# A change to a kernel

A Trainium2 kernel in raw Bass. Each change is traced through the code before it is run; then its result is given, and at the end why.

## The inputs

From the reference program:

~~~python
kernel_name = 'mk_decoder_preln_d2_seqx_r8_99a5a8'
~~~

The reference program's inputs, by name, type and shape:

~~~text
x: float32 [4, 256, 256]
ctx_2048: float32 [4, 256, 256]
itok_BxS_13_99985: int32 [4, 256]
L0_attn_Wqkv: float32 [256, 768]
L0_attn_Wo: float32 [256, 256]
L0_ffn_Wg: float32 [16, 256]
L0_ffn_W1: float32 [16, 176, 256]
L0_ffn_W3: float32 [16, 176, 256]
L0_ffn_W2: float32 [16, 256, 176]
L0_ffn_Ws1: float32 [352, 256]
L0_ffn_Ws3: float32 [352, 256]
L0_ffn_Ws2: float32 [256, 352]
L1_attn_w_qkv: float32 [768, 256]
L1_attn_w_proj: float32 [256, 256]
L1_ffn_w_gate: float32 [1024, 256]
L1_ffn_w_up: float32 [1024, 256]
L1_ffn_w_down: float32 [256, 1024]
L1_ffn_ln_weight: float32 [1024]
~~~

## The kernel

This version passes the check below. Parts that the changes do not touch are left out, as marked.

~~~python
from contextlib import ExitStack
import numpy as np
import concourse.bass as bass
from concourse import mybir
ALU = mybir.AluOpType
ACT = mybir.ActivationFunctionType
AX = mybir.AxisListType
F32 = mybir.dt.float32
F16 = mybir.dt.float16
BF16 = mybir.dt.bfloat16
I32 = mybir.dt.int32
U32 = mybir.dt.uint32
# ... lines 13 to 15 left out
B, S, D = 4, 256, 256
# ... lines 17 to 25 left out
MOE_TILES = -(-MOE_ROWS // P)
MOE_PAD = MOE_TILES * P
MOE_PAIRS = -(-MOE_TILES // 2)
E1, F1 = 4, 256
HASH_TILES = E1 * F1 // P
HASH_PAIRS = HASH_TILES // 2
# ... lines 32 to 35 left out
FP8_MAX = 448.0
FP8_LEAST = 2.0 ** -6
FP8_ROUND = 1.5 * 2.0 ** 20
MASKED = -1e30
# ... lines 40 to 49 stand in the diff
def slot_of(kind, b):
    return b % 3 if kind == "moe" else (b + 1) % 3
def last_read_of(kind, b):
    if kind == "moe":
        return ("moe", b - 3) if b >= 3 else None
    return ("moe", b + 1) if b < 3 else ("hash", 0)
def pairs_upto(kind, b):
    return MOE_PAIRS * (b + 1) if kind == "moe" else ALL_MOE + HASH_PAIRS * (b + 1)
def tiles_of(n):
    return 1 if n < ALL_MOE and 2 * (n % MOE_PAIRS) + 1 == MOE_TILES else 2
def is_mixed(it):
    return 2 <= it < ITS
W_COLS = KT * MOE_PAD
W_SLICE = W_COLS // B
# ... lines 64 to 70 stand in the diff
    return 0 if is_mixed(it) else 1
def out_bank(it):
    return 2 if it == ITS - 1 else 6
def turn_bank(it):
# ... lines 75 to 81 left out
def gate_bank(n):
    return 4 + n % 2 if n < ALL_MOE else (4, 5, 1)[(n - ALL_MOE) % 3]
def up_bank(n):
    return 5 - n % 2 if n < ALL_MOE else gate_bank(n)
# ... lines 86 to 112 left out
        self.sem, self.per = sem, per
    def at(self, turn, k):
        return turn * self.per + k
def decoder(nc, x, tok, w0, wg, ctxT, w1, w3, w2, tern, lnw, const, ident16, sel0, out):
    ctx = ExitStack()
    with ctx:
        cursor = [-(-nc.sbuf_base // 32) * 32]
        def sb(name, shape, dt, at=None):
            size = int(np.prod(shape[1:])) * {F32: 4, F16: 2, BF16: 2, I32: 4}[dt]
            if at is None:
# ... lines 123 to 127 left out
        def sig(name, per=1):
            return Signal(ctx.enter_context(nc.semaphore(name)), per)
# ... lines 130 to 147 left out
        wh = [sb(f"w{n}h", [P, W_COLS], F16) for n in (1, 3)]
        wl = [sb(f"w{n}l", [P, W_COLS], F16) for n in (1, 3)]
        w2f = sb("w2f", [P, W_COLS], F32)
        stage_at = cursor[0]
        stage = sb("stage", [P, 3, W_SLICE], F32)
# ... lines 153 to 228 left out
        free_at = 4 * -(-W_SLICE // 2)
        assert free_at + 4 * B * KT * D <= 2 * W_COLS
        cs, cq, ce, cm = [sb(name, [P, B, KT, D], F32, at=w_at + n * 2 * W_COLS + free_at)
                          for n, name in enumerate(("cs", "cq", "ce", "cm"))]
# ... lines 233 to 256 left out
        d_w2 = sig("d_w2")
        d_c = sig("d_c")
        d_wqkv = sig("d_wqkv")
# ... lines 260 to 266 stand in the diff
        d_out = sig("d_out", 16)
        k_pool = sig("k_pool")
        k_dve = sig("k_dve")
# ... lines 270 to 297 left out
        mx_ok = sig("mx_ok", 12)
# ... lines 299 to 303 left out
        p_ok = sig("p_ok", 12)
# ... lines 305 to 307 left out
        o_ok = sig("o_ok", 2)
# ... lines 309 to 320 left out
        cw_ok = sig("cw_ok")
        wst_hi = sig("wst_hi", 2)
        wst_lo = sig("wst_lo", 2)
# ... lines 324 to 353 left out
        order = [("head", 0), ("head", 1)]
        for it in range(ITS):
            order += [("router", it - 1)] * (1 <= it <= B)
            order += [("ffn", 0), ("ffn", 1)] * (it == ITS - 1)
            order += [("context", it) if it < B else ("tail", it - B)] + [("head", it + 2)] * (it + 2 < ITS)
        order += [("ffn", 2), ("ffn", 3)]
        ln_turn = {key: n for n, key in enumerate(order)}
        order = [("head", 0)]
        for it in range(ITS):
            order += [("head", it + 1)] * (it + 1 < B) + [("router", it - 1)] * (1 <= it <= B)
            order += [("output", it) if it < B else ("tail", it - B)]
        f_turn = {key: n for n, key in enumerate(order)}
        order = []
        for it in range(ITS):
            order += [("head", it + 1)] * (B <= it + 1 < ITS) + [("context", it) if it < B else ("output", it - B)]
        q_turn = {key: n for n, key in enumerate(order)}
        @block.sync
        def _(sp):
            sp.dma_start(xb[:, 0:1], x_v[:, 0:1]).then_inc(d_x.sem, 16)
            sp.dma_start(cst[:, :], const).then_inc(d_c.sem, 16)
            sp.dma_start(w0s[:, 0:KT * QKV], w0[:, 0:KT * QKV]).then_inc(d_wqkv.sem, 16)
            sp.dma_start(id16[:, :], ident16).then_inc(d_c.sem, 16)
            sp.dma_start(xb[:, 1:B], x_v[:, 1:B]).then_inc(d_rest.sem, 16)
            sp.dma_start(w0s[:, KT * QKV:2048], w0[:, KT * QKV:2048]).then_inc(d_w0.sem, 16)
            sp.dma_start(w0s[:, 2048:2080], wg).then_inc(d_w0.sem, 16)
            sp.dma_start(cs[:, :, :, :], ctxT).then_inc(d_ctx.sem, 16)
# ... lines 380 to 392 stand in the diff
                    sp.wait_ge(tern_q.sem, n)
                sp.dma_start(tstage[:, :], tern[:, n * TERN:(n + 1) * TERN]).then_inc(d_ts.sem, 16)
            sp.wait_ge(xm_ok.sem, B)
            sp.dma_start(cd[:, :, :, :], ctxT).then_inc(d_cd.sem, 16)
            sp.dma_start(lnwb[:, :], lnw[None, :].to_broadcast([P, INNER])).then_inc(d_lnw.sem, 16)
            with sp.Fori(0, B) as b:
                sp.wait_ge(f_add.sem, 2 * b + 2)
                sp.dma_start(out_v[:, bass.ds(b, 1)], xb[:, bass.ds(b, 1)]).then_inc(d_out.sem, 16)
            sp.wait_ge(d_out.sem, 16 * B)
        @block.gpsimd
        def _(g):
            def rsqrt_ln(kind, b):
                ln = ln_turn[kind, b]
                g.wait_ge(moments.sem, ln + 1)
                g.tensor_tensor(ve[:, ln % 2, :], mv[:, ln % 2, :, 1], half[:, 8:10], ALU.add).then_inc(veps.sem, 1)
                g.wait_ge(veps.sem, ln + 1)
                g.tensor_tensor(rstd[:, ln % 2, :], ve[:, ln % 2, :], half[:, 0:2], ALU.pow).then_inc(rstd_ok.sem, 1)
            def split_lo(b, n):
# ... lines 411 to 417 stand in the diff
                step[0] += 1
                ins.then_inc(p_step.sem, 1)
                g.wait_ge(p_step.sem, step[0])
# ... lines 421 to 467 left out
            rsqrt_ln("head", 0)
# ... lines 469 to 472 left out
            g.wait_ge(c_hi.sem, 1)
            g.tensor_tensor(cl[:, :, :, :], cs[:, :, :, :], ch[:, :, :, :], ALU.subtract).then_inc(c_lo.sem, 1)
            rsqrt_ln("head", 1)
# ... lines 476 to 491 stand in the diff
            rsqrt_ln("head", 4)
            rsqrt_ln("router", 2)
            rsqrt_ln("context", 3)
            rsqrt_ln("head", 5)
            rsqrt_ln("router", 3)
            ternary(1)
            rsqrt_ln("tail", 0)
            rsqrt_ln("head", 6)
            ternary(2)
            rsqrt_ln("tail", 1)
            rsqrt_ln("head", 7)
            ternary(3)
            rsqrt_ln("tail", 2)
            rsqrt_ln("ffn", 0)
            g.wait_ge(d_lnw.sem, 16)
            inner_product(0)
            rsqrt_ln("ffn", 1)
            rsqrt_ln("tail", 3)
            inner_product(1)
            rsqrt_ln("ffn", 2)
            inner_product(2)
            inner_product(3)
            rsqrt_ln("ffn", 3)
# ... lines 515 to 517 left out
        def _(pe):
# ... lines 519 to 532 left out
            def three(out_ap, lh, ll, rh, rl):
                terms = [(lh, rh), (lh, rl), (ll, rh)]
                for n, (a, c) in enumerate(terms):
# ... lines 536 to 538 left out
            def unit(n):
                first = 8 * (n // 3)
                return ([first + 2 * i for i in range(4)], P) if n % 3 == 0 else \
                       ([first + 4 * (n % 3 - 1) + 2 * i for i in range(2)], S)
# ... lines 543 to 557 left out
            def scores_max(it, n):
                if it == ITS:
                    return
                qT, kT = qTs[it % 2], kTs[it % 2]
# ... lines 562 to 570 stand in the diff
                    pe.wait_ge(mx_ok.sem, mx_ok.at(it, 2 * (n - 3) + 2))
                elif n < 2 and it:
                    pe.wait_ge(p_ok.sem, p_ok.at(it - 1, 10 + 2 * n))
                elif n == 2 and it:
                    pe.wait_ge(o_ok.sem, o_ok.at(it - 1, 2))
                tiles, width = unit(n)
                qt = 0 if n % 3 == 0 else 1
                first = max_bank(it, n)
                for par in range(2):
                    bank = ps[:, first + par, :].rearrange("p (h k) -> p h k", k=width)
                    pe.matmul(bank[:, :, width - P:width], idb[:, :], mask_qk[:, 0:len(tiles), :],
                              start=True, stop=False, skip_group_check=True)
                for i, h in enumerate(tiles):
                    for par in range(2):
                        r = 64 * par
                        mm = pe.matmul(ps[:, first + par, i * width:(i + 1) * width],
# ... lines 587 to 589 left out
            def maxima_turned(it):
                pe.wait_ge(m_lo.sem, m_lo.at(it, 1))
                if 2 <= it <= B + 1:
                    pe.wait_ge(cw_ok.sem, it - 1)
# ... lines 594 to 597 left out
            def scores_exp(it, n):
                qT, kT = qTs[it % 2], kTs[it % 2]
                back_by = 1 if is_mixed(it) else 2
                if n == 0:
                    pe.wait_ge(m_ok.sem, m_ok.at(it, 1))
                if n >= back_by:
                    pe.wait_ge(p_ok.sem, p_ok.at(it, 2 * (n - back_by) + 2))
                tiles, width = unit(n)
                kt, q0 = (1, P) if n % 3 == 0 else (0, 0)
                first = exp_bank(it, n)
                for par in range(2):
                    bank = ps[:, first + par, :].rearrange("p (h q) -> p h q", q=width)
                    pe.matmul(bank[:, :, 0:P], idb[:, :], mask_kq[:, 0:len(tiles), :],
                              start=True, stop=False, skip_group_check=True)
                for i, h in enumerate(tiles):
                    for part in range(2):
                        for par in range(2):
                            r = 64 * par
                            dst = ps[:, first + par, i * width:(i + 1) * width]
# ... lines 617 to 623 left out
            def values(it, grp):
                vt = vts[it % 2]
                at = (grp % 2) * S
                pe.wait_ge(p_ok.sem, p_ok.at(it, 6 * (grp // 2) + 4 + 2 * (grp % 2)))
                if grp == 0 and is_mixed(it) and it <= B:
                    pe.wait_ge(lg_d.sem, it)
                if grp == 2:
                    pe.wait_ge(oT_ok.sem, oT_ok.at(it, 1))
                    if is_mixed(it):
                        pe.wait_ge(o_ok.sem, o_ok.at(it, 1))
# ... lines 634 to 643 left out
            def back(it, h):
                pe.wait_ge(oT_ok.sem, oT_ok.at(it, h + 1))
                if h:
                    pe.wait_ge(o_ok.sem, o_ok.at(it, 1))
                elif not is_mixed(it) and it:
# ... lines 649 to 654 left out
            def first_turn(it):
# ... lines 656 to 661 left out
                if it < B:
                    turn32(y, y_ok.sem, ln_turn["head", it] + 1)
                else:
                    turn16(qh, hq_ok, it - B + 1)
            def project(it, j):
                if it == ITS:
                    return
                if j == 0:
                    pe.wait_ge(f_lo.sem if it < B else q_ev.sem, (f_turn if it < B else q_turn)["head", it] + 1)
# ... lines 671 to 681 left out
                        for kt in range(KT):
                            mm = pe.matmul(ps[:, bank, 0:z - a], lh(kt), wt0[:, kt * QKV + a:kt * QKV + z],
                                           start=(kt == 0), stop=(kt == 1))
# ... lines 685 to 692 stand in the diff
            def router_norm_turned(b):
                turn32(yr, y_ok.sem, ln_turn["router", b] + 1, bank=0)
            def logits(b):
# ... lines 696 to 703 left out
            def gate(n):
                kind, b, p = pair_of(n)
                turn = n - ALL_MOE
# ... lines 707 to 712 stand in the diff
                    pe.wait_ge(xm_ok.sem, B)
                else:
                    pe.wait_ge(e_add.sem, turn - 2)
                if p == 0:
                    pe.wait_ge(f_lo.sem, f_turn["router" if kind == "moe" else "tail", b] + 1)
                first_product(n, 0, gate_bank(n), e_a)
            def up(n):
                kind, b, p = pair_of(n)
                if kind == "moe":
                    if n:
                        pe.wait_ge(e_hc.sem, n)
                    first_product(n, 1, up_bank(n), e_b)
            def first_product(n, which, bank, ready):
                kind, b, p = pair_of(n)
                s = slot_of(kind, b)
                for par in range(tiles_of(n)):
                    for m, (a, c) in enumerate(((0, 0), (0, 1), (1, 0))):
                        for kt in range(KT):
                            w = (wh, wl)[a][which][:, kt * MOE_PAD + (2 * p + par) * P:kt * MOE_PAD + (2 * p + par + 1) * P] \
# ... lines 732 to 734 left out
                mm.then_inc(ready.sem, 1)
            def spread(n):
                kind, b, p = pair_of(n)
# ... lines 738 to 743 stand in the diff
                                   cT[:, b * S:(b + 1) * S], start=True, stop=True)
                mm.then_inc(e_c.sem, 1)
            def down(n):
                kind, b, p = pair_of(n)
                last = tiles_of(n) - 1
                if kind == "moe":
                    pe.wait_ge(e_hc.sem, n + 1)
                    if p == 0 and b:
                        pe.wait_ge(xm_ok.sem, b)
                    bank, first, final = 1, p == 0, n + 1 == pairs_upto(kind, b)
                else:
                    pe.wait_ge(e_hb.sem, n + 1)
                    if n == ALL_MOE:
                        pe.wait_ge(d_cd.sem, 16)
                    bank, first, final = gate_bank(n), True, True
                for par in range(last + 1):
                    w = w2f[:, (2 * p + par) * D:(2 * p + par + 1) * D] if kind == "moe" else cd[:, p, par, :]
                    for j in range(JT):
                        mm = pe.matmul(ps[:, bank, j * D:(j + 1) * D],
                                       hs[:, n % 4, par * S + j * P:par * S + (j + 1) * P], w,
                                       start=(first and par == 0 and j == 0), stop=(final and par == last),
# ... lines 765 to 781 stand in the diff
                if c == 0:
                    pe.wait_ge(fr_ev.sem, b + 1)
                if u == 0:
# ... lines 785 to 795 left out
                elif t == 4:
                    pe.wait_ge(e_add.sem, HASH_PAIRS * B)
# ... lines 798 to 805 left out
            def rounded_turned(b):
                pe.wait_ge(fr_ok.sem, b + 1)
                first = ffn_turn_bank(2 * b)
# ... lines 809 to 813 left out
                for kt in range(KT):
                    for j in range(JT):
                        mm = pe.transpose(bank16(first)[:, kt * S + j * P:kt * S + (j + 1) * P],
# ... lines 817 to 837 left out
            def phase_a(it):
                routes = 1 <= it <= B
# ... lines 840 to 853 left out
                if routes:
# ... lines 855 to 863 left out
                if routes:
# ... lines 865 to 900 left out
                ups(it, 6)
                scores_max(it + 1, 1)
                outs(it, 6)
# ... lines 904 to 909 stand in the diff
                pe.wait_ge(f_lo.sem, f_turn["output", it] + 1)
                if it == 0:
                    pe.wait_ge(w0_lo.sem, 2)
# ... lines 913 to 928 left out
                    for kt in range(KT):
                        mm = pe.matmul(ps[:, 6 + j, kt * D:(kt + 1) * D], yTh[:, kt, j * P:(j + 1) * P],
                                       c8[:, it, kt, :], start=True, stop=True)
# ... lines 932 to 939 stand in the diff
                maxima_turned(it + 1)
                gates(it, 11)
                ups(it, 11)
# ... lines 943 to 946 left out
                outs(it, 13)
            def phase_b1(it):
                b = it - B
# ... lines 950 to 955 stand in the diff
                outs(it, 7)
                scores_max(it + 1, 3)
                gates(it, 8)
# ... lines 959 to 968 left out
                scores_max(it + 1, 4)
                outs(it, 8)
                gates(it, 9)
# ... lines 972 to 979 stand in the diff
                ups(it, 10)
                turn32(yr, y_ok.sem, ln_turn["tail", b] + 1, turn_bank(it))
                outs(it, 10)
# ... lines 983 to 999 left out
            pe.wait_ge(k_dve.sem, 1)
            pe.wait_ge(k_pool.sem, 3)
            for n in range(6):
# ... lines 1003 to 1013 stand in the diff
                phase_b1(it)
            pe.wait_ge(f_lo.sem, 4 * B)
            gates(ITS, 0)
# ... lines 1017 to 1040 left out
        def _(act):
            first_cols = KT * QKV
            def split_hi(kind, b, dst, bank=7):
                act.wait_ge(fT.sem, f_turn[kind, b] + 1)
                act.activation(dst, ps[:, bank, :].rearrange("p (k t) -> p k t", k=KT), ACT.Copy).then_inc(f_hi.sem, 1)
            def quantised(kind, b, bank=7):
                act.wait_ge(q_T.sem, q_turn[kind, b] + 1)
                act.activation(yTh[:, :, :], bank16(bank)[:, 0:KT * S].rearrange("p (k t) -> p k t", k=KT),
                               ACT.Copy).then_inc(q_ev.sem, 1)
            def experts_hi(kind, b, bank):
                older = last_read_of(kind, b)
                if older is not None and older[0] == "moe":
                    act.wait_ge(e_b.sem, pairs_upto(*older))
                elif older is not None:
                    act.wait_ge(e_a.sem, pairs_upto(*older))
                split_hi("router" if kind == "moe" else "tail", b, yah[:, slot_of(kind, b), :, :], bank)
            def stacks(it, j):
# ... lines 1058 to 1062 left out
                act.activation(vts[it % 2][:, j, :, 0:HD], ps[:, 7, 0:D].rearrange("p (h c) -> p h c", h=H), ACT.Copy,
                               scale=1.0 if it < B else scalh[:, it % 2, j:j + 1]).then_inc(v_ok.sem, 1)
                for slot in range(2):
                    act.activation(qst[:, j, :, slot * HD:(slot + 1) * HD], q, ACT.Copy)
                    last = act.activation(kst[:, j, :, 2 * slot * HD:(2 * slot + 1) * HD], k, ACT.Copy)
                last.then_inc(qk_hi.sem, 1)
            def turned_queries(it, u):
# ... lines 1070 to 1072 left out
                act.activation(qTs[it % 2][:, 4 * u:4 * u + 4, :], bank16(6)[:, :].rearrange("p (a t) -> p a t", a=4),
                               ACT.Copy).then_inc(st_a.sem, 1)
            def maxima_high(it):
                act.wait_ge(mx_ok.sem, mx_ok.at(it, 12))
                for j in range(JT):
                    last = act.activation(mtok[:, j, :, 0:H], nmx[:, j, None, :].to_broadcast([P, 2, H]), ACT.Copy)
                last.then_inc(m_hi.sem, 1)
            def maxima_turned(it):
                act.wait_ge(m_T.sem, m_T.at(it, 1))
                act.activation(mT[:, :], bank16(0, BF16)[:, 0:S], ACT.Copy).then_inc(m_ok.sem, 1)
            def exponentials(it, n):
# ... lines 1084 to 1086 left out
                for par in range(2):
                    dst = pk1[n // 3][:, par, :] if n % 3 == 0 else pk0[:, n % 3 - 1, par, :]
                    act.activation(dst, ps[:, exp_bank(it, n) + par, :], ACT.Exp,
                                   scale=float(HD) ** -0.5).then_inc(p_ok.sem, 1)
            def first_turn(it):
                if it < B:
                    split_hi("head", it, yTh[:, :, :])
                elif it < ITS:
                    quantised("head", it)
            def router_exp(b):
                act.wait_ge(lg_d.sem, b + 1)
                act.activation(lex[:, :, :], lgt[:, :, :], ACT.Exp).then_inc(lg_ex.sem, 1)
            def router_turned(b):
# ... lines 1100 to 1110 stand in the diff
                for i, (a, z) in enumerate(zip(cuts, cuts[1:])):
                    if n or i:
                        act.wait_ge(abs_ok.sem, i + (2 * n + 1 if n else 0))
                    act.activation(absj[:, 0:z - a], tstage[:, a:z], ACT.Abs,
                                   accum_out=asum[:, i:i + 1]).then_inc(abs_ok.sem, 1)
            def silu_of(n):
                act.wait_ge(e_a.sem, n + 1)
                if n >= 4:
                    act.wait_ge(e_dn.sem, n - 3)
# ... lines 1120 to 1127 stand in the diff
                               ACT.Copy).then_inc(fr_ev.sem, 1)
            def silu(t, c):
                b, j = divmod(t, 2)
                u = 2 * t + c
# ... lines 1132 to 1139 left out
            def down(t):
                for c in range(2):
                    act.wait_ge(f_qT.sem, f_qT.at(t, c + 1))
                    act.activation(fqT[:, t % 2, 4 * c:4 * c + 4, :],
                                   ps[:, ffn_turn_bank(t) + c, :].rearrange("p (c t) -> p c t", c=4),
                                   ACT.Copy, bias=-ROUND).then_inc(f_ev.sem, 1)
            def phase_a(it):
                routes = 1 <= it <= B
                exponentials(it, 0)
                sil(it, 0)
                if it + 1 < B:
                    first_turn(it + 1)
                if it == ITS - 1:
                    rounded_turned(0)
# ... lines 1154 to 1159 stand in the diff
                exponentials(it, 2)
# ... lines 1161 to 1174 stand in the diff
                exponentials(it, 4)
                sil(it, 4)
                stacks(it + 1, 1)
                exponentials(it, 5)
                if it == ITS - 1:
                    squares(0)
                    down(0)
# ... lines 1182 to 1204 stand in the diff
                if it == 3:
                    magnitudes(1)
                sil(it, 11)
                sil(it, 12)
# ... lines 1209 to 1214 stand in the diff
                    silu(1, 1)
                    rounded_turned(1)
# ... lines 1217 to 1224 stand in the diff
                sil(it, 10)
                experts_hi("hash", b, turn_bank(it))
                if b < 2:
# ... lines 1228 to 1231 left out
            act.activation(w0h[:, 0:first_cols], w0s[:, 0:first_cols], ACT.Copy).then_inc(w0_hi.sem, 1)
            first_turn(0)
            act.wait_ge(d_w0.sem, 32)
            act.activation(w0h[:, first_cols:], w0s[:, first_cols:], ACT.Copy).then_inc(w0_hi.sem, 1)
# ... lines 1236 to 1242 left out
            for it in range(B):
                phase_a(it)
                phase_b0(it)
            for it in range(B, ITS):
                phase_a(it)
                phase_b1(it)
            sil(ITS, 0)
            down(1)
            for k in range(1, HASH_PAIRS):
# ... lines 1252 to 1255 left out
            for t in range(2, 2 * B):
# ... lines 1257 to 1264 left out
                if t > 2:
                    down(t - 1)
            down(2 * B - 1)
        @block.vector
        def _(dve):
            start, count = [0], [0]
            def link(ins):
                count[0] += 1
                ins.then_inc(v_step.sem, 1)
                dve.wait_ge(v_step.sem, start[0] + count[0])
# ... lines 1275 to 1279 left out
            def to_e4m3_part(out16, src, e, m, part):
# ... lines 1281 to 1286 left out
                return TT(out16, e, m, ALU.subtract)
            def moments_of(kind, b):
                ln = ln_turn[kind, b]
                for j in range(JT):
                    last = dve.bn_stats(st[:, ln % 2, j, :], tile_of(b % B, j))
                last.then_inc(stats.sem, 1)
                dve.wait_ge(stats.sem, ln + 1)
                for j in range(JT):
                    last = dve.bn_aggr(mv[:, ln % 2, j, :], st[:, ln % 2, j, :])
                last.then_inc(moments.sem, 1)
            def normalised(kind, b, dst=y, own=True):
                ln = ln_turn[kind, b]
                dve.wait_ge(rstd_ok.sem, ln + 1)
                for j in range(JT):
                    last = TS(dst[:, j, :], tile_of(b % B, j), mv[:, ln % 2, j, 0:1], rstd[:, ln % 2, j:j + 1],
                              ALU.subtract, ALU.mult)
                last.then_inc(y_ok.sem, 1)
                if own:
# ... lines 1305 to 1315 left out
            def token_experts():
# ... lines 1317 to 1323 left out
                TT(toh[:, :, :], tge[:, :, 0:E1], tge[:, :, 1:E1 + 1], ALU.subtract).then_inc(t_ok.sem, 1)
            def first_weights_low(part):
                a, z = ((0, KT * QKV), (KT * QKV, 2080))[part]
                dve.wait_ge(w0_hi.sem, part + 1)
                TT(w0l[:, a:z], w0s[:, a:z], w0h[:, a:z], ALU.subtract).then_inc(w0_lo.sem, 1)
# ... lines 1329 to 1345 left out
            def split_lo(kind, b, dst, high, bank=7):
                dve.wait_ge(f_hi.sem, f_turn[kind, b] + 1)
                TT(dst, ps[:, bank, :].rearrange("p (k t) -> p k t", k=KT), high, ALU.subtract).then_inc(f_lo.sem, 1)
            def experts_lo(kind, b, bank):
                s = slot_of(kind, b)
                split_lo("router" if kind == "moe" else "tail", b, yal[:, s, :, :], yah[:, s, :, :], bank)
# ... lines 1352 to 1363 left out
            def low_parts(it, j):
# ... lines 1365 to 1369 left out
                TT(qst[:, j, :, 2 * HD:3 * HD], q, qst[:, j, :, 0:HD], ALU.subtract)
                TT(kst[:, j, :, HD:2 * HD], k, kst[:, j, :, 0:HD], ALU.subtract).then_inc(qk_st.sem, 1)
# ... lines 1372 to 1377 left out
            def maximum(it, n):
# ... lines 1379 to 1381 left out
                first = 8 * (n // 3) + (4 * (n % 3 - 1) if n % 3 else 0)
                heads, width = (4, P) if n % 3 == 0 else (2, S)
                for par in range(2):
                    dve.tensor_reduce(nmx[:, int(n % 3 > 0), first + par:first + 2 * heads:2],
                                      ps[:, max_bank(it, n) + par, :].rearrange("p (h k) -> p h k", k=width),
                                      AX.X, ALU.max, negate=True).then_inc(mx_ok.sem, 1)
            def maxima_low(it):
# ... lines 1389 to 1391 left out
                for j in range(JT):
                    last = TT(mtok[:, j, :, H:2 * H], nmx[:, j, None, :].to_broadcast([P, 2, H]), mtok[:, j, :, 0:H], ALU.subtract)
# ... lines 1394 to 1397 left out
            def normal(it, h):
# ... lines 1399 to 1406 left out
                last.then_inc(o_ok.sem, 1)
            def first_norm(it):
                if it == ITS:
                    return
                normalised("head", it, y, it >= B)
# ... lines 1412 to 1415 left out
            def first_low(it):
                if it < B:
                    split_lo("head", it, yTl[:, :, :], yTh[:, :, :])
# ... lines 1419 to 1456 left out
            def router_experts(b):
                for j in range(JT):
                    last = TT(cw[:, j, :].rearrange("p (g e) -> p g e", g=4), prob[:, j, :].rearrange("p (g e) -> p g e", g=4),
                              gs[:, j, :, None].to_broadcast([P, 4, 4]), ALU.mult)
                link(last)
                for j in range(JT):
                    last = TT(mk[:, j, 0:E0].rearrange("p (g e) -> p g e", g=4), cw[:, j, :].rearrange("p (g e) -> p g e", g=4),
                              gs1[:, j, :, None].to_broadcast([P, 4, 4]), ALU.add)
                link(last)
                for j in range(JT):
                    last = dve.max(tt[:, j, :], mk[:, j, 0:E0])
                link(last)
                link(dve.tensor_copy(tt[:, :, 4:8], mk[:, :, 16:20]))
                for j in range(JT):
                    last = dve.match_replace(mr[:, j, :], tt[:, j, :], mk[:, j, :], 0.0)
                link(last)
                link(TT(cw[:, :, :], mk[:, :, 0:E0], mr[:, :, 0:E0], ALU.subtract))
                link(dve.tensor_copy(ctk[:, :, 0:E0], cw[:, :, :]))
                TT(ctk[:, :, E0:2 * E0], cw[:, :, :], ctk[:, :, 0:E0], ALU.subtract).then_inc(ctk_ok.sem, 1)
            def times_up(n):
                dve.wait_ge(e_sil.sem, n + 1)
                if n < ALL_MOE:
                    dve.wait_ge(e_b.sem, n + 1)
                w = tiles_of(n) * S
                TT(hs[:, n % 4, 0:w], hs[:, n % 4, 0:w], ps[:, up_bank(n), 0:w], ALU.mult).then_inc(e_hb.sem, 1)
            def times_share(n):
                dve.wait_ge(e_hb.sem, n + 1)
                dve.wait_ge(e_c.sem, n + 1)
                w = tiles_of(n) * S
                TT(hs[:, n % 4, 0:w], hs[:, n % 4, 0:w], ps[:, gate_bank(n), 0:w], ALU.mult).then_inc(e_hc.sem, 1)
            def own_added(n):
                kind, b, p = pair_of(n)
                turn = n - ALL_MOE
                dve.wait_ge(e_dn.sem, n + 1)
                if turn:
                    dve.wait_ge(e_add.sem, turn)
                else:
                    dve.wait_ge(t_ok.sem, 1)
                for j in range(JT):
                    last = dve.scalar_tensor_tensor(tile_of(b, j), ps[:, gate_bank(n), j * D:(j + 1) * D],
                                                    toh[:, 2 * b + j, p:p + 1], tile_of(b, j), ALU.mult, ALU.add)
# ... lines 1498 to 1516 stand in the diff
                    dve.wait_ge(t_scale.sem, 4)
                else:
                    dve.wait_ge(fr_T.sem, b)
                int8(y, [(gg[:, b % 2, 0, :], 2), (gg[:, b % 2, 1, :], 3)], qh, fr_ok)
            def inner(t, c):
                b, j = divmod(t, 2)
# ... lines 1523 to 1525 left out
                cols = slice(c * 512, (c + 1) * 512)
                dve.scalar_tensor_tensor(fh[:, j, cols], ps[:, ffn_banks(t, c)[1], :], gg[:, b % 2, 1, j:j + 1],
                                         fs[:, j, cols], ALU.mult, ALU.mult).then_inc(f_h.sem, 1)
# ... lines 1529 to 1543 left out
            def added(t):
                b, j = divmod(t, 2)
# ... lines 1546 to 1548 left out
            def phase_a(it):
                routes = 1 <= it <= B
                if it == 0:
                    first_weights_low(1)
                if routes:
                    moments_of("router", it - 1)
# ... lines 1555 to 1559 left out
                if routes:
# ... lines 1561 to 1568 left out
                own(it, 0)
                hb(it, 1)
                if routes:
                    experts_lo("moe", it - 1, 0)
                hc(it, 1)
                if routes:
# ... lines 1575 to 1577 left out
                own(it, 1)
# ... lines 1579 to 1586 left out
                if routes:
                    router_groups(it - 1)
                own(it, 2)
                normal(it, 0)
                if it == ITS - 1:
                    moments_of("ffn", 1)
# ... lines 1593 to 1596 left out
                own(it, 3)
# ... lines 1598 to 1600 left out
                hb(it, 4)
                if it == 0:
                    context_rounded(2)
# ... lines 1604 to 1609 stand in the diff
                hb(it, 5)
                turned_keys(it + 1, 1)
                if it == 0:
# ... lines 1613 to 1619 left out
                own(it, 5)
# ... lines 1621 to 1623 left out
                own(it, 6)
                dve.wait_ge(o_ok.sem, o_ok.at(it, 2))
            def ending(it):
                hb(it, 11)
                hc(it, 11)
                own(it, 11)
# ... lines 1630 to 1639 stand in the diff
            blocks = lambda t: t[:, :, :, :].rearrange("p e k (n c) -> p (e k n) c", n=2)
            def phase_b0(it):
                b = it
                split_lo("output", b, yTl[:, :, :], yTh[:, :, :])
# ... lines 1644 to 1646 left out
                dve.wait_ge(att_ok.sem, b + 1)
                TT(xj(b), xj(b), ps[:, 6, :].rearrange("p (j d) -> p j d", j=JT), ALU.add).then_inc(x_ok.sem, 1)
                dve.wait_ge(x_ok.sem, 2 * b + 1)
# ... lines 1650 to 1655 stand in the diff
                link(TS(sf[:, 0:4], am[:, 0:4], 1e-4, None, ALU.max))
                TS(sd[:, 0:4], sf[:, 0:4], 1.0 / FP8_MAX, None, ALU.mult)
                link(dve.reciprocal(ri[:, 0:4], sf[:, 0:4]))
# ... lines 1659 to 1664 left out
                if b < B - 2:
                    moments_of("head", b + 2)
                own(it, 8)
                maximum(it + 1, 4)
# ... lines 1669 to 1676 stand in the diff
                own(it, 9)
                maxima_low(it + 1)
                if b < B - 2:
# ... lines 1680 to 1689 left out
                own(it, 10)
                ending(it)
            def phase_b1(it):
# ... lines 1693 to 1699 left out
                own(it, 7)
# ... lines 1701 to 1705 left out
                last.then_inc(xt_ok.sem, 1)
                if it == ITS - 1:
                    inner(1, 0)
# ... lines 1709 to 1722 stand in the diff
                own(it, 9)
                maxima_low(it + 1)
                hb(it, 10)
                hc(it, 10)
                experts_lo("hash", b, turn_bank(it))
                own(it, 10)
                ending(it)
            dve.wait_ge(d_x.sem, 16)
            moments_of("head", 0)
            constants_made()
            normalised("head", 0, y, False)
# ... lines 1734 to 1745 left out
            moments_of("head", 1)
# ... lines 1747 to 1750 left out
            for it in range(B):
                phase_a(it)
                phase_b0(it)
            for it in range(B, ITS):
                phase_a(it)
# ... lines 1756 to 1759 left out
            moments_of("ffn", 2)
            hb(ITS, 1)
            added(1)
            own(ITS, 1)
# ... lines 1764 to 1766 left out
            own(ITS, 2)
            hb(ITS, 3)
            inner(2, 1)
            own(ITS, 3)
            own(ITS, HASH_PAIRS)
            for t in range(3, 2 * B):
                if t == 4:
                    moments_of("ffn", 3)
# ... lines 1775 to 1786 left out
def kernel(x, ctx_2048, itok_BxS_13_99985, L0_attn_Wqkv, L0_attn_Wo, L0_ffn_Wg, L0_ffn_W1, L0_ffn_W3, L0_ffn_W2,
# ... lines 1788 to 1798 left out
    w1 = padded([np.asarray(L0_ffn_W1).reshape(E0 * INTER, D), L0_ffn_Ws1])
    w3 = padded([np.asarray(L0_ffn_W3).reshape(E0 * INTER, D), L0_ffn_Ws3])
    w2 = padded([np.asarray(L0_ffn_W2).transpose(0, 2, 1).reshape(E0 * INTER, D), np.asarray(L0_ffn_Ws2).T])
    arrays = {
# ... lines 1803 to 1807 left out
        "w1": rows(w1.T), "w3": rows(w3.T), "w2": rows(w2),
# ... lines 1809 to 1821 left out
~~~

## The check

Each version is built for the chip and then run in the instruction-level simulator with its race detector on. The run must end, and the outputs must be finite and agree with the reference within bounds. A version can fail by a data race, a semaphore race, a deadlock, NaN or inf, wrong values, a read of memory that it has not written, or a refusal by the build. The simulator fills memory that was never written with NaN and refuses most reads of bytes that still belong to an earlier tile. The race detector takes semaphore waits and drains, with what follows from them, as order. Queue order serves between TensorE's matmuls and transposes, except in the row-tile case below; on another engine it does not order a compute instruction's write after an earlier compute instruction's read, whatever the distance. It also counts as data races, when nothing orders them, two engines on one PSUM bank and 32-partition quadrant, reads included; two matmuls from different row tiles of one tiling mode into one bank and quadrant; and two Pool instructions in which different Q7 cores both read or both write the same 16 partitions, the cores being counted from each operand's start partition. A wait on an engine's compute instruction covers its earlier compute instructions. Most reads of SBUF or PSUM bytes last written under another tensor's name are refused, padding included.

## Change 1, to the kernel above

~~~diff
--- before.py
+++ after.py
@@ -40,10 +40,14 @@
 MAX_BANKS = (2, 4, 0)
 ITS = 2 * B
 ALL_MOE = B * MOE_PAIRS
-MIXED = {it: (MOE_PAIRS * (it - 2), MOE_PAIRS) for it in range(2, 2 + B)}
-MIXED[6] = (ALL_MOE, 2 * HASH_PAIRS)
-MIXED[7] = (ALL_MOE + 2 * HASH_PAIRS, HASH_PAIRS)
-MIXED[8] = (ALL_MOE + 3 * HASH_PAIRS, HASH_PAIRS)
+PLACES = 13
+SECOND_HALF = 7
+PLACED = {divmod(PLACES * (b + 1) + SECOND_HALF + p, PLACES): MOE_PAIRS * b + p
+          for b in range(B) for p in range(MOE_PAIRS)}
+for b, (it, k) in enumerate(((B + 1, 9), (B + 2, 0), (B + 3, 0), (ITS, 0))):
+    PLACED.update({(it, k + p): ALL_MOE + HASH_PAIRS * b + p for p in range(HASH_PAIRS)})
+def pair_at(it, k):
+    return PLACED.get((it, k))
 def pair_of(n):
     return ("moe", n // MOE_PAIRS, n % MOE_PAIRS) if n < ALL_MOE else \
            ("hash", (n - ALL_MOE) // HASH_PAIRS, (n - ALL_MOE) % HASH_PAIRS)
@@ -64,7 +68,7 @@
 LOW_PIECE = 400
 TERN = 2048
 def max_bank(it, n):
-    return 2 if is_mixed(it - 1) else MAX_BANKS[n % 3]
+    return 2 if is_mixed(it) else MAX_BANKS[n % 3]
 def exp_bank(it, n):
     return 2 if is_mixed(it) else 2 + 2 * (n % 2)
 def back_bank(it):
@@ -260,7 +264,7 @@
         d_w0 = sig("d_w0")
         d_ctx = sig("d_ctx")
         d_sel = sig("d_sel")
-        d_wst = [sig(f"d_w{n}", 16) for n in (1, 3)]
+        d_wst = [sig(f"d_wst{n}", 16) for n in range(3)]
         d_ts = sig("d_ts", 16)
         d_lnw = sig("d_lnw")
         d_cd = sig("d_cd")
@@ -380,13 +384,13 @@
             sp.dma_start(tki[:, :], tok).then_inc(d_sel.sem, 16)
             sp.dma_start(sels[0:33, :], sel0).then_inc(d_sel.sem, 16)
             sp.wait_ge(w0_lo.sem, 2)
-            for b in range(B):
-                if b == 1:
+            for q in range(2 * B):
+                b, n = divmod(q, 2)
+                if q == 3:
                     sp.dma_start(w2f[:, :], w2).then_inc(d_w2.sem, 16)
-                for n, w in enumerate((w1, w3)):
-                    if b:
-                        sp.wait_ge(wst_lo.sem, wst_lo.at(b - 1, n + 1))
-                    sp.dma_start(stage[:, n, :], w[:, b * W_SLICE:(b + 1) * W_SLICE]).then_inc(d_wst[n].sem, 16)
+                if q >= 3:
+                    sp.wait_ge(wst_lo.sem, q - 2)
+                sp.dma_start(stage[:, q % 3, :], (w1, w3)[n][:, b * W_SLICE:(b + 1) * W_SLICE]).then_inc(d_wst[q % 3].sem, 16)
             sp.wait_ge(wst_lo.sem, 2 * B)
             for n in range(4):
                 if n:
@@ -411,7 +415,8 @@
                 g.wait_ge(wst_hi.sem, wst_hi.at(b, n + 1))
                 for a in range(0, W_SLICE, LOW_PIECE):
                     cols = slice(b * W_SLICE + a, b * W_SLICE + a + LOW_PIECE)
-                    last = g.tensor_tensor(wl[n][:, cols], stage[:, n, a:a + LOW_PIECE], wh[n][:, cols], ALU.subtract)
+                    last = g.tensor_tensor(wl[n][:, cols], stage[:, (2 * b + n) % 3, a:a + LOW_PIECE], wh[n][:, cols],
+                                           ALU.subtract)
                 last.then_inc(wst_lo.sem, 1)
             step = [0]
             def stepped(ins):
@@ -476,16 +481,16 @@
             for n in range(2):
                 split_lo(0, n)
             rsqrt_ln("context", 0)
-            rsqrt_ln("head", 2)
             split_lo(1, 0)
             split_lo(1, 1)
+            rsqrt_ln("head", 2)
+            split_lo(2, 0)
             rsqrt_ln("router", 0)
-            for n in range(2):
-                split_lo(2, n)
+            split_lo(2, 1)
             split_lo(3, 0)
+            split_lo(3, 1)
             rsqrt_ln("context", 1)
             rsqrt_ln("head", 3)
-            split_lo(3, 1)
             rsqrt_ln("router", 1)
             rsqrt_ln("context", 2)
             ternary(0)
@@ -562,9 +567,9 @@
                 if n % 3 == 0:
                     pe.wait_ge(st_a.sem, st_a.at(it, n // 3 + 1))
                     pe.wait_ge(st_d.sem, st_d.at(it, n // 3 + 1))
-                if is_mixed(it - 1):
+                if is_mixed(it):
                     if n == 0:
-                        pe.wait_ge(p_ok.sem, p_ok.at(it - 1, 12))
+                        pe.wait_ge(p_ok.sem, p_ok.at(it - 1, 12 if is_mixed(it - 1) else 10))
                     else:
                         pe.wait_ge(mx_ok.sem, mx_ok.at(it, 2 * n))
                 elif n >= 3:
@@ -685,8 +690,7 @@
                 mm.then_inc(qkv_ok.sem, 1)
             def router_turned(it):
                 pe.wait_ge(ctk_ok.sem, it)
-                if not is_mixed(it):
-                    pe.wait_ge(mx_ok.sem, mx_ok.at(it + 1, 12))
+                pe.wait_ge(o_ok.sem, o_ok.at(it, 2))
                 for j in range(JT):
                     mm = pe.transpose(bank16(0)[:, j * P:(j + 1) * P], ctk[:, j, :], id16[:, :])
                 mm.then_inc(cw_T.sem, 1)
@@ -707,6 +711,8 @@
                 if kind == "moe":
                     if n:
                         pe.wait_ge(e_hb.sem, n)
+                    else:
+                        pe.wait_ge(p_ok.sem, p_ok.at(1, 12))
                 elif turn < 2:
                     pe.wait_ge(e_hc.sem, ALL_MOE)
                 elif turn == 2:
@@ -738,6 +744,8 @@
                 if kind == "hash":
                     return
                 pe.wait_ge(e_sil.sem, n + 1)
+                if p == 0:
+                    pe.wait_ge(cw_ok.sem, b + 1)
                 for par in range(tiles_of(n)):
                     mm = pe.matmul(ps[:, gate_bank(n), par * S:(par + 1) * S],
                                    sels[:, (2 * p + par) * P:(2 * p + par + 1) * P],
@@ -765,17 +773,19 @@
                                        skip_group_check=True)
                 mm.then_inc(e_dn.sem, 1)
             def gates(it, k):
-                if k < MIXED.get(it, (0, 0))[1]:
-                    gate(MIXED[it][0] + k)
+                n = pair_at(it, k)
+                if n is not None:
+                    gate(n)
             def ups(it, k):
-                if k < MIXED.get(it, (0, 0))[1]:
-                    up(MIXED[it][0] + k)
+                n = pair_at(it, k)
+                if n is not None:
+                    up(n)
             def outs(it, k):
-                first, count = MIXED.get(it, (0, 0))
-                if k < count:
-                    spread(first + k)
-                if 0 < k <= count:
-                    down(first + k - 1)
+                n, older = pair_at(it, k), pair_at(it, k - 1)
+                if n is not None:
+                    spread(n)
+                if older is not None:
+                    down(older)
             def gate_up(t, c):
                 b, j = divmod(t, 2)
                 u = 2 * t + c
@@ -904,6 +914,8 @@
             def phase_b0(it):
                 gates(it, 7)
                 turn32(o, o_ok.sem, o_ok.at(it, 2))
+                if it:
+                    router_turned(it)
                 ups(it, 7)
                 scores_max(it + 1, 2)
                 outs(it, 7)
@@ -932,8 +944,6 @@
                 mm.then_inc(xa_ok.sem, 1)
                 outs(it, 9)
                 scores_max(it + 1, 5)
-                if it:
-                    router_turned(it)
                 gates(it, 10)
                 ups(it, 10)
                 outs(it, 10)
@@ -950,6 +960,8 @@
                 gates(it, 7)
                 scores_max(it + 1, 2)
                 ups(it, 7)
+                if b == 0:
+                    router_turned(it)
                 turn16(qq, q_ok, it + 1, turn_bank(it))
                 if it == ITS - 1:
                     gate_up(1, 0)
@@ -972,8 +984,6 @@
                 scores_max(it + 1, 5)
                 ups(it, 9)
                 outs(it, 9)
-                if b == 0:
-                    router_turned(it)
                 if it + 1 < ITS:
                     maxima_turned(it + 1)
                 gates(it, 10)
@@ -1003,11 +1013,11 @@
                 scores_max(0, n)
             maxima_turned(0)
             for it in range(B):
-                if it == 2:
+                phase_a(it)
+                if it == 1:
                     pe.wait_ge(wst_lo.sem, 2 * B)
                     pe.wait_ge(d_w2.sem, 16)
                     pe.wait_ge(d_sel.sem, 32)
-                phase_a(it)
                 phase_b0(it)
             for it in range(B, ITS):
                 phase_a(it)
@@ -1100,11 +1110,12 @@
                 act.wait_ge(cw_T.sem, b + 1)
                 act.activation(cT[0:33, b * S:(b + 1) * S], bank16(0)[0:33, 0:S], ACT.Copy).then_inc(cw_ok.sem, 1)
             def slices(b, n):
-                act.wait_ge(d_wst[n].sem, 16 * b + 16)
+                act.wait_ge(d_wst[(2 * b + n) % 3].sem, 16 * ((2 * b + n) // 3) + 16)
                 if b == 1 and n == 0:
                     act.wait_ge(c_done.sem, 1)
                     act.wait_ge(c_lo.sem, 1)
-                act.activation(wh[n][:, b * W_SLICE:(b + 1) * W_SLICE], stage[:, n, :], ACT.Copy).then_inc(wst_hi.sem, 1)
+                act.activation(wh[n][:, b * W_SLICE:(b + 1) * W_SLICE], stage[:, (2 * b + n) % 3, :],
+                               ACT.Copy).then_inc(wst_hi.sem, 1)
             def magnitudes(n):
                 act.wait_ge(d_ts.sem, 16 * (n + 1))
                 cuts = (0, 768, 1536, 2048) if n == 0 else (0, 1024, 2048)
@@ -1120,8 +1131,9 @@
                 w = tiles_of(n) * S
                 act.activation(hs[:, n % 4, 0:w], ps[:, gate_bank(n), 0:w], ACT.Silu).then_inc(e_sil.sem, 1)
             def sil(it, k):
-                if k < MIXED.get(it, (0, 0))[1]:
-                    silu_of(MIXED[it][0] + k)
+                n = pair_at(it, k)
+                if n is not None:
+                    silu_of(n)
             def rounded_turned(b):
                 act.wait_ge(fr_T.sem, b + 1)
                 act.activation(fyT[:, b % 2, :, :], bank16(ffn_turn_bank(2 * b))[:, 0:KT * S].rearrange("p (k t) -> p k t", k=KT),
@@ -1154,6 +1166,8 @@
                 exponentials(it, 1)
                 if it + 1 >= B:
                     first_turn(it + 1)
+                if it == 1:
+                    slices(2, 1)
                 if routes:
                     experts_hi("moe", it - 1, 0)
                 sil(it, 1)
@@ -1161,14 +1175,14 @@
                 if it == ITS - 1:
                     silu(0, 0)
                 if it < 2:
-                    slices(2 * it, 0)
+                    slices(3 * it, 0)
                 sil(it, 2)
                 if routes:
                     router_exp(it - 1)
                 exponentials(it, 3)
                 stacks(it + 1, 0)
                 if it < 2:
-                    slices(2 * it, 1)
+                    slices(3 * it, 1)
                 sil(it, 3)
                 if it == ITS - 1:
                     silu(0, 1)
@@ -1182,23 +1196,22 @@
                 turned_queries(it + 1, 0)
                 sil(it, 5)
                 turned_queries(it + 1, 1)
-                if it == 1:
-                    slices(3, 0)
                 if it == 2:
                     magnitudes(0)
                 sil(it, 6)
             def phase_b0(it):
                 sil(it, 7)
                 split_hi("output", it, yTh[:, :, :])
-                if it < 2:
-                    slices(2 * it + 1, 0 if it == 0 else 1)
+                if it:
+                    router_turned(it - 1)
+                if it == 0:
+                    slices(1, 0)
+                    slices(1, 1)
                 sil(it, 8)
                 quantised("context", it)
                 if it == 0:
-                    slices(1, 1)
+                    slices(2, 0)
                 sil(it, 9)
-                if it:
-                    router_turned(it - 1)
                 maxima_high(it + 1)
                 sil(it, 10)
                 maxima_turned(it + 1)
@@ -1209,6 +1222,8 @@
             def phase_b1(it):
                 b = it - B
                 sil(it, 7)
+                if b == 0:
+                    router_turned(it - 1)
                 quantised("output", b, turn_bank(it))
                 if it == ITS - 1:
                     silu(1, 0)
@@ -1217,8 +1232,6 @@
                     squares(1)
                 sil(it, 8)
                 sil(it, 9)
-                if b == 0:
-                    router_turned(it - 1)
                 if it + 1 < ITS:
                     maxima_high(it + 1)
                     maxima_turned(it + 1)
@@ -1498,19 +1511,26 @@
                 last.then_inc(e_add.sem, 1)
                 dve.wait_ge(e_add.sem, turn + 1)
             def hb(it, k):
-                if k < MIXED.get(it, (0, 0))[1]:
-                    times_up(MIXED[it][0] + k)
+                n = pair_at(it, k)
+                if n is not None:
+                    times_up(n)
             def hc(it, k):
-                if MIXED.get(it, (ALL_MOE, 0))[0] < ALL_MOE and k < MIXED[it][1]:
-                    times_share(MIXED[it][0] + k)
+                n = pair_at(it, k)
+                if n is not None and n < ALL_MOE:
+                    times_share(n)
             def own(it, k):
-                first, count = MIXED.get(it, (0, 0))
-                if first >= ALL_MOE and 0 < k <= count:
-                    own_added(first + k - 1)
+                older = pair_at(it, k - 1)
+                if older is not None and older >= ALL_MOE:
+                    own_added(older)
             def experts_added(b):
                 dve.wait_ge(e_dn.sem, pairs_upto("moe", b))
                 TT(xj(b), xj(b), ps[:, 1, :].rearrange("p (j d) -> p j d", j=JT), ALU.add).then_inc(xm_ok.sem, 1)
                 dve.wait_ge(xm_ok.sem, b + 1)
+            def mixture_added(it):
+                if 2 <= it < 2 + B:
+                    experts_added(it - 2)
+                if 2 <= it < ITS - 2:
+                    moments_of("head", it + 2)
             def rounded_norm(b):
                 normalised("ffn", b)
                 if b == 0:
@@ -1604,6 +1624,8 @@
                 low_parts(it + 1, 1)
                 hc(it, 4)
                 turned_keys(it + 1, 0)
+                if routes:
+                    router_experts(it - 1)
                 own(it, 4)
                 if it == ITS - 1:
                     rounded(0)
@@ -1630,10 +1652,7 @@
                 hb(it, 12)
                 hc(it, 12)
                 own(it, 12)
-                if 2 <= it < 2 + B:
-                    experts_added(it - 2)
-                if 2 <= it < ITS - 2:
-                    moments_of("head", it + 2)
+                own(it, 13)
                 if it == ITS - 2:
                     moments_of("ffn", 0)
             xj = lambda b: xs[:, 2 * b:2 * b + 2, :]
@@ -1650,6 +1669,7 @@
                 moments_of("context", b)
                 own(it, 7)
                 maximum(it + 1, 3)
+                mixture_added(it)
                 normalised("context", b)
                 four = lambda t: t[:, :, :].rearrange("p j (k c) -> p (j k) c", k=KT)
                 link(dve.tensor_reduce(am[:, 0:4], four(y), AX.X, ALU.max, apply_absolute_value=True))
@@ -1669,8 +1689,6 @@
                 for j in range(JT):
                     last = TT(cmb[:, j, :, :], sd[:, 2 * j:2 * j + 2, None].to_broadcast([P, KT, 2]), csw[:, b, :, :], ALU.mult)
                 link(last)
-                if b:
-                    router_experts(b - 1)
                 hb(it, 9)
                 hc(it, 9)
                 maximum(it + 1, 5)
@@ -1709,14 +1727,13 @@
                 hb(it, 8)
                 dve.wait_ge(xt_ok.sem, b + 1)
                 moments_of("tail", b)
+                mixture_added(it)
                 maximum(it + 1, 4)
                 hc(it, 8)
                 normalised("tail", b, yr, False)
                 if it == ITS - 1:
                     inner(1, 1)
                 own(it, 8)
-                if b == 0:
-                    router_experts(it - 1)
                 hb(it, 9)
                 maximum(it + 1, 5)
                 hc(it, 9)
~~~

### Trace

1. Hunks in order.
- `PLACED`/`pair_at` replace `MIXED`.
- `max_bank` tests `is_mixed(it)`.
- `d_wst` has three semaphores, and the SP loop runs over q = 0..7 with `stage` slot q%3.
- Pool `split_lo` reads slot (2b+n)%3, and its calls are reordered among the `rsqrt_ln` calls.
- PE `scores_max` waits change. `router_turned` waits on `o_ok` and moves to place 7. `gate(0)` waits on `p_ok`, `spread` waits on `cw_ok`, and `gates`/`ups`/`outs` use `pair_at`. The weight waits come after `phase_a(1)`.
- ACT: `slices` is renumbered and moved, `sil` uses `pair_at`, and `router_turned` is earlier.
- DVE: `hb`/`hc`/`own` use `pair_at`, `mixture_added` is new and sits in the b phases, `router_experts` is in `phase_a`, and `own(it, 13)` is added.

2. Placement. The old calls reach k = 12 with outs 13, so 13 mixture pairs fit `PLACES`. For b=0, p=0, 20 divides to (1,7); p=5 gives (1,12), p=6 gives (2,0) and p=12 gives (2,6). For b=3 the range is (4,7)..(5,6). Hash goes to (5,9)..(5,12), (6,0..3), (7,0..3) and (8,0..3), with no key taken twice. n rises monotonically with (it,k). The pair at (it,12) gets `down` in `outs(it, 13)`. Then `outs(it+1, 0)` looks up (it+1,-1), which is None, so nothing is doubled. For hash 0 the last pair is added by the new `own(it, 13)`.

3. Staging DMA. q=0,1,2 need no `wst_lo` wait. q=3 waits `wst_lo` 1, meaning slot 0 has been read by Pool, whose `wst_hi` wait means ACT has read it too. q=5 waits 3 and q=7 waits 5. On the ACT side, q=4 waits `d_wst[1]` at 32 (q=1 and q=4), and q=6 waits `d_wst[0]` at 48 (q=0,3,6). Two DMAs of one semaphore are never in flight together, because q+3 is issued only after q was consumed. `stage` was already `[P, 3, W_SLICE]`, so slot 2 is in bounds. Whether another tensor is laid over slot 2 early stands in omitted lines.

4. Order of slices. ACT runs (0,0),(0,1) in phase_a(0), then (1,0),(1,1),(2,0) in b0(0), then (2,1),(3,0),(3,1) in phase_a(1). That is q = 0..7, and Pool takes the same order. Can they lock? ACT (1,1) needs split_lo(0,0), which precedes context 0 on Pool. ACT (2,0) needs split_lo(0,1). ACT (3,1) needs `wst_lo` 5, that is split_lo(2,0), which stands behind head 2, whose moments come in b0(0). Router 0 on Pool follows split_lo(2,0), which uses a slice already made in b0(0). No cycle. The `c_done` and `c_lo` waits still come before the first write to slice 1.

5. Are the weights ready before pair 0? PE waits `wst_lo` 8, `d_w2` and `d_sel` after phase_a(1) and before `gates(1, 7)`. All eight splits precede rsqrt context 1 on Pool, and the last of their ACT sources are in phase_a(1). The wait can be met.

6. PSUM in it=1. `exp_bank(1, n)` still uses banks 2..5, and pair 0 writes 4 and 5. The new `p_ok.at(1, 12)` covers every exponential. `scores_max(2, n)` now uses banks 2 and 3. n=0 waits `p_ok.at(1, 10)`, so units 0..4 are read; unit 5 sits in banks 4 and 5. n≥1 waits `mx_ok.at(2, 2n)`, the previous unit. `maximum` uses the same `max_bank`. For it=1 itself the old banks (2,4,0) and waits remain.

7. Bank 1 as accumulator. In it=1 `back_bank` is 1. `down(0)` at outs(1,8) comes after `turn32(o, ...)`, which waits `o_ok.at(1, 2)`, so those reads have ended. For b=1, `down(13)` at outs(2,8) waits `xm_ok` 1. DVE gives that in `mixture_added(2)`, which needs `e_dn` 13 from outs(2,7). Does DVE first need something behind outs(2,8)? It needs `maximum(3, 3)`. The b0 position of `scores_max(it+1, 3)` is omitted; b1 prints it before gates 8, and DVE runs `hc(it, 8)` between maxima 3 and 4, which agrees. In b1, it=4, `down(39)` waits `xm_ok` 3, and DVE reaches it after `hb(it, 8)` and `xt_ok`, both fed before outs 8.

8. Router coefficients. `router_experts(it-1)` now follows `router_groups(it-1)` inside phase_a. PE `router_turned(1)` waits `ctk_ok` 1 and all normals. The removed `mx_ok` wait guarded bank 0 against `scores_max(2, 2)` and `(2, 5)`, which now use bank 2. ACT copies after its output split, and PE has issued that transpose before. `spread(0)` then waits `cw_ok` 1. `maxima_turned(2)` waits `cw_ok` 1 before reusing bank 0.
For it=4 the next PE instruction is `turn16(qq, ..., turn_bank(it))`. If that bank were 0 it would meet the ACT copy; `turn_bank` is omitted, so no finding rests on it.

9. Rewriting `ctk`. DVE rewrites it one iteration later. In between it waits on maxima from PE matmuls issued behind `router_turned`, which covers the transposes' reads.

10. Layer-norm order. `ln_turn` wants router, context or tail, then head it+2. DVE does moments context, then `mixture_added` with head 4 at it=2 and head 5 at it=3. In b1 it is tail, then head 6, and tail 1, then head 7. Parity slots: head 6 = L, tail 1 = L+1, head 7 = L+2, so head 7 overwrites head 6's statistics. ACT turns head 6 in phase_a(5), so its normalisation lies before b1(5). The context statistics, read after the new moments, are in the other slot. The Pool order agrees.

11. Expert input slots. moe 3 (slot 0) is written at it=4 and waits `e_b` 13; moe 0 ended at (2,6). hash 0 (slot 1) waits moe 1, ended at (3,6). hash 1 (slot 2) is written at it=5 after moe 2 ended at (4,6). hash 2 (slot 0) is written at it=6 after (5,6). hash 3 waits hash 0's gates. All can be met.

12. Hash 0 at it=5. Turn 0 waits `e_hc` 52, given by `hc(5, 6)`. Turn 2 (bank 1) at (5,11) waits `xm_ok` 4 from `mixture_added(5)`. `down(52)` at outs(5,10) waits `d_cd`. SP first needs `tern_q` 3, and ternary(2) stands on Pool behind head 6, whose moments are in b1(4); then it needs `xm_ok` 4, which is met earlier in b1(5). Turn 3 waits `e_add` 1 from `own(5, 10)`, which needs only outs(5,10). `t_ok` comes from `token_experts`, whose call is omitted.

13. Last iterations. At it=7 and it=8 the turns are 8..11 and 12..15 at k=0..3, as before. `own(ITS, HASH_PAIRS)` looks up (8,3), the last pair. it=6 ends with outs and own at 4.

14. Weighing. Counts, slots and banks close in every printed place. The riskiest new access is pair 0 writing banks 4 and 5 in it=1, closed by `pe.wait_ge(p_ok.sem, p_ok.at(1, 12))`. The remaining doubt lies in omitted lines: the layout over `stage` slot 2, `turn_bank(4)` and the `token_experts` call. The forecast is that the version will pass.

Verdict before the run: it passes the check (chance of passing: 73 in 100).

### Result

The version passed the check. It also gave the right result on a Trainium2 chip.

## Why change 1 passed

A near version failed with a semaphore race:

~~~text
SemaphoreRace: Activation (I-5114) waits for semaphore $108 d_w1 >= 16, which can be met by SP (I-183) (incremented it to 16) and also by SP (I-185) (incremented it to 32): on hardware the wait may pass after either.
~~~

From that version to this one:

~~~diff
--- before.py
+++ after.py
@@ -265,5 +265,5 @@
         d_ctx = sig("d_ctx")
         d_sel = sig("d_sel")
-        d_wst = [sig(f"d_w{n}", 16) for n in (1, 3)]
+        d_wst = [sig(f"d_wst{n}", 16) for n in range(3)]
         d_ts = sig("d_ts", 16)
         d_lnw = sig("d_lnw")
@@ -391,5 +391,5 @@
                 if q >= 3:
                     sp.wait_ge(wst_lo.sem, q - 2)
-                sp.dma_start(stage[:, q % 3, :], (w1, w3)[n][:, b * W_SLICE:(b + 1) * W_SLICE]).then_inc(d_wst[n].sem, 16)
+                sp.dma_start(stage[:, q % 3, :], (w1, w3)[n][:, b * W_SLICE:(b + 1) * W_SLICE]).then_inc(d_wst[q % 3].sem, 16)
             sp.wait_ge(wst_lo.sem, 2 * B)
             for n in range(4):
@@ -1111,5 +1111,5 @@
                 act.activation(cT[0:33, b * S:(b + 1) * S], bank16(0)[0:33, 0:S], ACT.Copy).then_inc(cw_ok.sem, 1)
             def slices(b, n):
-                act.wait_ge(d_wst[n].sem, 16 * b + 16)
+                act.wait_ge(d_wst[(2 * b + n) % 3].sem, 16 * ((2 * b + n) // 3) + 16)
                 if b == 1 and n == 0:
                     act.wait_ge(c_done.sem, 1)
~~~

The place most easily broken is the weight staging ring. The change lets SP run three slices ahead: only `if q >= 3: sp.wait_ge(wst_lo.sem, q - 2)` holds it back. Slices q=0 and q=2 both belong to w1 (n = 0), so both DMAs can be in flight together.

The near version counted them per weight, with `.then_inc(d_wst[n].sem, 16)`. Its message says that the Activation wait `d_w1 >= 16` can be met by SP I-183 (to 16) or I-185 (to 32). These are q=0 and q=2, the first two DMAs that increment that semaphore. The DMA page of the Trainium skill gives the chip side: increments of two DMAs in flight on one semaphore mix, so the count does not prove that the first has landed; one semaphore per in-flight slot is needed.

This version increments `d_wst[q % 3]`, and ACT waits for `16 * ((2 * b + n) // 3) + 16` on the same index. The next DMA on that semaphore is q+3. It is issued after `wst_lo` reaches q+1, hence after Pool's low split of slice q, which itself waits on `wst_hi` from the ACT copy that waited for slice q. Each semaphore thus has one DMA in flight. In the old kernel the wait on `wst_lo.at(b - 1, n + 1)` did this for two slots.

The trace in hindsight. The forecast was right. Step 3 decided it: "q+3 is issued only after q was consumed"; its sampled values, 32 for q=4 and 48 for q=6, recount correctly. Step 4's `wst_lo` 5 for slice (3,1), q=7, is right too. Step 2's 20 and (5,6), and step 12's `e_hc` 52, hold. One supporting remark in step 7 is not borne out: the printed `phase_b1` of DVE runs `hc(it, 8)` after `maximum(it + 1, 4)`, not between maxima 3 and 4, and its place in `phase_b0` is omitted. The doubts in step 14 rested on omitted lines: the layout over `stage` slot 2, `turn_bank(4)` and the `token_experts` call. The pass in the simulator and the right result on the chip settle that none of them breaks this version. Step 7 also inferred the place of `scores_max(it+1, 3)` in `phase_b0` from `phase_b1`.

To carry over. When a staging ring gets more slots and the producer runs further ahead, check that each completion semaphore belongs to a slot, not to a source tensor, and that the slot's next DMA waits for a signal that follows the wait on its previous one.
